# A change to a kernel

A Trainium2 kernel in raw Bass. Each change is traced through the code before it is run; then its result is given, and at the end why.

## The inputs

From the reference program:

~~~python
kernel_name = 'mk_decoder_postln_d1_seqx_r8_9d1c9c'
~~~

The reference program's inputs, by name, type and shape:

~~~text
x: float32 [4, 256, 512]
ctx_4096: float32 [4, 1601, 512]
mask_1x1xSxS2_ff0: float32 [1, 1, 256, 1601]
L0_attn_w_gate: float32 [1376, 512]
L0_attn_w_up: float32 [1376, 512]
L0_attn_w_down: float32 [512, 1376]
L0_xattn_Wq: float32 [4096, 512]
L0_xattn_Wk: float32 [1024, 512]
L0_xattn_Wv: float32 [1024, 512]
L0_xattn_Wo: float32 [512, 4096]
L0_xattn_q_norm_w: float32 [128]
L0_xattn_k_norm_w: float32 [128]
L0_ffn_route_w: float32 [8, 512]
L0_ffn_A: float32 [8, 16, 512]
L0_ffn_Bw: float32 [8, 512, 16]
~~~

## The kernel

This version passes the check below. Parts that the changes do not touch are left out, as marked.

~~~python
from contextlib import ExitStack
from dataclasses import dataclass
import concourse.bass as bass
from concourse import mybir
from concourse.alu_op_type import AluOpType as ALU
ACT = mybir.ActivationFunctionType
F32 = mybir.dt.float32
BF16 = mybir.dt.bfloat16
F32R = mybir.dt.float32r
U32 = mybir.dt.uint32
P = 128
B, S, D = 4, 256, 512
KV = 1601
I = 1376
H, G, HD = 32, 8, 128
E, R = 8, 16
# ... lines 17 to 43 left out
def done(step):
    return AHEAD + 1 + step
# ... lines 46 to 59 left out
    def done(self, ins):
        self.n += 1
        ins.then_inc(self.sem, 1)
    def wait(self, behind=0):
# ... lines 64 to 66 left out
class Chip:
    def __init__(self, nc, ctx):
        self.nc, self.ctx, self.sems, self.small_at = nc, ctx, {}, AT_SMALL
        self.psum = ctx.enter_context(nc.psum_tensor("banks", [P, 8, 512], F32))
# ... lines 71 to 77 left out
    def at(self, name, shape, place, dt=F32):
        return self.nc.alloc_sbuf_tensor_at(name, shape, dt, offset=SBUF_START + 4 * place)
    def small(self, name, shape, dt=F32):
# ... lines 81 to 99 left out
def gate_and_up(chip, abs_s, xT, WgT, WuT, pS, keys):
    sem, psum, raw = chip.sem, chip.psum, chip.raw
# ... lines 102 to 117 left out
    g_ps, u_ps = psum[:, 0:GB, 0:GW], psum[:, GB:2 * GB, 0:GW]
# ... lines 119 to 203 left out
    def tensor(pe):
        pe.wait_ge(pads, 4)
        with pe.Fori(0, TT // 2) as i:
            for s in range(2):
                t = 2 * i + s
                pe.wait_ge(x_lo_done, done(t))
                for m, free, ready in ((0, s_done, g_done), (1, p_done, u_done)):
                    pe.wait_ge(free, done(t - 1))
                    for c in range(CT):
                        pe.wait_ge(w_lo_done, CT * m + c + 1)
                        for b in range(GB):
                            w = slice(b * GW, (b + 1) * GW)
                            last = product(pe, psum[:, GB * m + b, 0:GW], x_hi[:, s, c], x_lo[:, s, c],
# ... lines 217 to 230 left out
def key_banks(chip, s):
    return chip.psum[:, 2 * s:2 * s + 2, :].rearrange("p b n -> p (b n)")
# ... lines 233 to 242 left out
def keys_and_values(chip, abs_s, k_sb, WkT, WvT, ctxT, kS, vS, down):
    sem, psum = chip.sem, chip.psum
# ... lines 245 to 293 left out
    v_ps = psum[:, v_bank:v_bank + NB, :].rearrange("p b n -> p (b n)")
    BODY = 2 * RING
# ... lines 296 to 365 left out
    def scalar(act):
# ... lines 367 to 410 left out
        act.copy(v_sb[:, s % 2, 0:512], psum[:, v_bank, :]).then_inc(v_half_sb, 1)
# ... lines 412 to 414 left out
        act.copy(v_sb[:, s % 2, 512:N], psum[:, v_bank + 1, :]).then_inc(v_sb_done, 1)
# ... lines 416 to 497 left out
        def project(i, s, which, out, blocks=range(NB), first=False):
# ... lines 499 to 544 left out
def down_and_norm(chip, keep, x1T_hi, x1T_lo, x, WdT, pS, x1S, k_sb, queries):
    sem, psum, ident = chip.sem, chip.psum, chip.ident
# ... lines 547 to 572 left out
    def hT_ps(s):
        return psum[:, 3 * s:3 * s + 3, :].rearrange("p b n -> p (b n)")[:, 0:GN]
    def y_ps(s):
        return psum[:, 6 + s, :]
# ... lines 577 to 718 left out
        before, per_trip, trips = own.n, 6, (LAST - FIRST + 1) // 2
# ... lines 720 to 797 left out
def queries(chip, x1T_hi, x1T_lo, WqT, qn, kn, qS, attention):
    sem, psum, ident = chip.sem, chip.psum, chip.ident
    HG = H // G
    W = HG * HD
    BODY = 2 * TT
    TRIPS = G // 2
    LAG = 3
# ... lines 805 to 833 left out
    def upcoming(i, s):
        if not last_trip(i) or s + LAG < TT:
            return s + LAG
        return s + LAG - 1 if TT <= s + LAG - 1 < BODY else None
# ... lines 838 to 883 left out
    def squares(act, i, s):
# ... lines 885 to 887 left out
        for h in range(HG):
            last = act.activation(square[:, s % 2, h * HD:(h + 1) * HD], psum[:, bank(i, s), h * HD:(h + 1) * HD],
# ... lines 890 to 894 left out
    def scalar(act):
        def step(i, s):
            ahead = upcoming(i, s)
            if ahead is not None:
                squares(act, i, ahead)
# ... lines 900 to 903 left out
        for s in range(1, LAG):
            squares(act, 0, s)
        steps(act, step)
    def split_lo(dve, i, r, c):
        dve.wait_ge(w_hi_done, done(CT * (2 * i + r) + c))
        dve.tensor_tensor(w_lo[r][:, c], w_raw[:, r, c], w_hi[r][:, c].bitcast(F32), ALU.subtract
                          ).then_inc(w_lo_done, 1)
    def split_first_lo(dve):
        dve.wait_ge(wn_in, 32)
        dve.scalar_tensor_tensor(w_qk[:], wn[:, 0:1], -float(HD) ** -0.5, wn[:, 1:2], ALU.mult, ALU.mult
                                 ).then_inc(w_qk_done, 1)
        for c in range(CT):
            split_lo(dve, 0, 0, c)
    def vector(dve):
        def norm(i, s):
            n = BODY * i + s
            dve.wait_ge(rstd_done, done(n))
            dve.wait_ge(qT_done, done(n - 4))
            dve.tensor_tensor(q_sb[:, s % 4].rearrange("p (h d) -> p h d", h=HG),
                              psum[:, bank(i, s)].rearrange("p (h d) -> p h d", h=HG),
                              rstd[:, s % TT].unsqueeze(2).to_broadcast((P, HG, HD)), ALU.mult
                              ).then_inc(q_sb_done, 1)
        def turned(i, s):
            n = BODY * i + s
            dve.wait_ge(qT_done, done(n))
            dve.wait_ge(qT_out[s % 4], landed(BODY // 4 * i + s // 4 - 1))
            dve.tensor_scalar(qT_sb[:, s % 4], psum[:, bank(i, s)], w_qk[:, 0:1], None, ALU.mult
                              ).then_inc(qT_sb_done, 1)
        def step(i, s):
            if 1 <= s % TT <= CT and not last_group(i, s):
                split_lo(dve, i + s // TT, 1 - s // TT, s % TT - 1)
            norm(i, s)
            if last_trip(i):
                attention.early["vector"](dve, s - TT)
            turned(i, s)
        dve.wait_ge(w_qk_done, 1)
        steps(dve, step)
    def project(pe, i, s):
        i, s = (i + 1, s - BODY) if s >= BODY else (i, s)
        r, t = s // TT, s % TT
        pe.wait_ge(qT_sb_done, done(BODY * i + s - (4 if last_group(i, s) else TT)))
        for c in range(CT):
            if t == 0:
                pe.wait_ge(w_lo_done, done(CT * (2 * i + r) + c))
            at = slice(t * P, (t + 1) * P)
            last = product(pe, psum[:, bank(i, s)], x1T_hi[:, c, at], x1T_lo[:, c, at], w_hi[r][:, c], w_lo[r][:, c],
                           c == 0, c == CT - 1)
        last.then_inc(q_done, 1)
    def tensor(pe):
        def step(i, s):
            ahead = upcoming(i, s)
            if ahead is not None:
                project(pe, i, ahead)
            pe.wait_ge(q_sb_done, done(BODY * i + s))
            for h in range(HG):
                last = pe.transpose(psum[:, bank(i, s), h * P:(h + 1) * P], q_sb[:, s % 4, h * HD:(h + 1) * HD], ident)
            last.then_inc(qT_done, 1)
            if last_trip(i):
                attention.early["tensor"](pe, s - TT)
        project(pe, 0, 2)
        pe.wait_ge(sem("x1T_lo_done"), done(TT - 1))
        steps(pe, step)
    def open_counts(eng, which):
        if which == "sync":
            begin_dma(eng, *w_in, *qT_out)
        if which == "gpsimd":
            begin(eng, var_done, rstd_done)
        if which == "scalar":
            begin(eng, w_hi_done, ssq_done)
        if which == "vector":
            begin(eng, w_lo_done, q_sb_done, qT_sb_done)
        if which == "tensor":
            begin(eng, q_done, qT_done)
    return Stage(sync, gpsimd, scalar, vector, tensor, {
        "open": open_counts, "first_loads": first_loads, "norm_weights": norm_weights, "project": project,
        "split_first_hi": split_first_hi, "split_first_lo": split_first_lo, "squares": squares})
def attention(chip, mask, qS, kS, vS, oS, output):
    sem, psum, ident, raw = chip.sem, chip.psum, chip.ident, chip.raw
    ITEMS = B * G
    UNITS = 2 * ITEMS
    QT = 4
    QW = QT * P
    SB, SW = 4, 402
# ... lines 987 to 993 stand in the diff
    TRIPS = UNITS // BODY
    AT = {0: 1, 2: 2, 5: 3, 10: 0}
    INVERT_AT = {0: 0, 3: 1, 5: 2, 8: 3}
    BY_VECTOR = sorted((at + 1 + LAG) % NT for at in AT)
    BY_SCALAR = [kt for kt in range(NT) if kt not in BY_VECTOR]
    assert NT * BODY % RING == 0 and KP >= KV + KV % 2
    ends = [0, KP, KP + NT * HD, KP + NT * HD + 2 * QW]
    k_raw, v_raw, q_raw = (raw[:, a:b] for a, b in zip(ends, ends[1:]))
    minus_mask = chip.at("minus_mask", [P, S // P, KP], AT_ABS)
    p_sb = [chip.at("p_even", [P, QT, KP], AT_ABS + S // P * KP), chip.at("p_odd", [P, QT, KP], AT_R1)]
    def pair(name, n, *places):
        return [chip.at(f"{name}{s}", [P, n], place, F32R) for s, place in enumerate(places)]
    k_hi = pair("k_hi", KP, AT_C, AT_R0)
    k_lo = pair("k_lo", KP, AT_C + KP, AT_R0 + KP)
    q_hi = pair("q_hi", 2 * QW, AT_C + 2 * KP, AT_R0 + 2 * KP)
    q_lo = pair("q_lo", 2 * QW, AT_C + 2 * KP + 2 * QW, 48416)
    v_hi = pair("v_hi", NT * HD, 44704, 49440)
    v_lo = pair("v_lo", NT * HD, 46752, AT_R1 + QT * KP)
    pT_hi = chip.at("pT_hi", [P, RING, QW], AT_R1 + 2 * CT * T, F32R)
    pT_lo = chip.at("pT_lo", [P, RING, QW], AT_R1 - RING * QW, F32R)
    o_sb = chip.at("o_sb", [P, 2, QW], 51104)
    t_min = chip.small("t_min", [P, 2 * QT])
# ... lines 1016 to 1022 stand in the diff
    v_hi_done, v_lo_done = sem("v_hi_done"), sem("v_lo_done")
    s_done = sem("s_done_a")
    t_done, e_done, inv_done, p_done = sem("t_done"), sem("e_done"), sem("inv_done"), sem("p_done_a")
    pT_done, pT_lo_done = sem("pT_done"), sem("pT_lo_done")
    pT_hi_act, pT_hi_dve = sem("pT_hi_act"), sem("pT_hi_dve")
    pv_done = sem("pv_done")
    o_done = sem("o_done")
    o_out = [sem(f"o_out{s}") for s in range(2)]
    pool_passed, dve_passed = sem("pool_passed_a"), sem("dve_passed_a")
    o_ps = psum[:, SB + TB, :]
    def banked(ap):
        return ap.rearrange("p (b n) -> p b n", b=SB)
    def rows(kt):
        return P if kt < NT - 1 else KR
    def schedule(eng, position):
        with eng.Fori(0, TRIPS - 1) as i:
            for u in range(BODY):
                for kt in range(NT):
                    position(i, u, kt)
        for u in range(BODY):
            for kt in range(NT):
                position(TRIPS - 1, u, kt)
    def last_trip(i):
        return isinstance(i, int) and i == TRIPS - 1
    def exists(i, u):
        return u < BODY or not last_trip(i)
    def scored(u, kt):
        return (u + 1, AT[kt]) if AT[kt] else (u + 2, 0)
    def transposed(u, kt):
        return (u, kt + LAG) if kt + LAG < NT else (u + 1, kt + LAG - NT)
    def tile(i, u, j):
        return QT * (BODY * i + u) + j
    def key_step(i, u, kt):
        return NT * (BODY * i + u) + kt
    def share_step(i, u, kt, share):
        return len(share) * (BODY * i + u) + share.index(kt)
    KQ = [(k_raw, k_hi, k_lo, slice(0, KP // 2)), (k_raw, k_hi, k_lo, slice(KP // 2, KP)),
          (q_raw, q_hi, q_lo, slice(0, 2 * QW))]
    V = [(v_raw, v_hi, v_lo, slice(0, NT * HD // 2)), (v_raw, v_hi, v_lo, slice(NT * HD // 2, NT * HD))]
    SPLIT_AT = {1: 0, 4: 1, 9: 2}
    def splits(i, u, kt, kq, v):
        if kt not in SPLIT_AT:
            return
        if u % 2 and not last_trip(i):
            kq(2 * i + u // 2 + 2, u // 2 % 2, SPLIT_AT[kt])
        if not u % 2 and SPLIT_AT[kt] < len(V) and not (last_trip(i) and u):
            v(2 * i + u // 2 + 1, (u // 2 + 1) % 2, SPLIT_AT[kt])
    def load_kq(sp, item):
        sp.dma_start(k_raw[:, 0:KV], kS[item % G, :, bass.ds(item // G * KV, KV)]).then_inc(k_in, 16)
        sp.dma_start(q_raw, qS[item]).then_inc(q_in, 16)
    def load_v(sp, item):
        sp.dma_start(v_raw[:, 0:(NT - 1) * HD].rearrange("p (t d) -> p t d", d=HD),
                     vS[bass.ds(item // G * KV, KV - KR), bass.ds(item % G * HD, HD)
                        ].rearrange("(t p) d -> p t d", p=P)).then_inc(v_in, 16)
    def load_last_v(sp, item):
        sp.dma_start(v_raw[0:KR, (NT - 1) * HD:NT * HD],
                     vS[bass.ds(item // G * KV + (KV - KR), KR), bass.ds(item % G * HD, HD)]
                     ).then_inc(v_in, 16)
    def first_loads(sp):
        load_kq(sp, 0)
        for r in range(S // P):
            sp.dma_start(minus_mask[:, r, 0:KV], mask[r * P:(r + 1) * P, :]).then_inc(mask_in, 16)
        load_v(sp, 0)
    def last_v(sp):
        sp.wait_ge(pads, 3)
        load_last_v(sp, 0)
    def sync(sp):
        def load_next_kq(item):
            sp.wait_ge(kq_lo, done(len(KQ) * item - 1))
            load_kq(sp, item)
        def load_next_v(item):
            sp.wait_ge(v_lo_done, done(len(V) * item - 1))
            load_v(sp, item)
            load_last_v(sp, item)
        def position(i, u, kt):
            if kt == 1 and not last_trip(i):
                if u % 2:
                    load_next_v(2 * i + u // 2 + 2)
                else:
                    load_next_kq(2 * i + u // 2 + 2)
# ... lines 1103 to 1108 left out
            if kt == NT - 1:
# ... lines 1110 to 1131 left out
    def early_gpsimd(pool, s):
        if s == -2:
# ... lines 1134 to 1138 left out
            pool.memset(v_raw[P // 2:P, (NT - 1) * HD:NT * HD], 0.0).then_inc(pads, 1)
# ... lines 1140 to 1150 left out
    def gpsimd(pool):
        def position(i, u, kt):
            if kt in INVERT_AT and exists(i, u + 1):
# ... lines 1154 to 1167 left out
    def split_v_hi(act, item, slot, n):
        raw, hi, _, at = V[n]
        act.wait_ge(v_in, landed(2 * item + 1))
        act.wait_ge(pv_done, done(NT * 2 * (item - 1) - 1))
# ... lines 1172 to 1179 left out
        if s == -1:
            act.wait_ge(pads, 3)
            for n in range(len(KQ)):
                split_kq_hi(act, 0, 0, n)
        if 2 <= s < 6:
            exp(act, 0, 0, s - 2)
        if s in (6, 7):
            split_v_hi(act, 0, 0, s - 6)
        if s == 7:
            exp(act, 0, 1, 0)
    def scalar(act):
        def split_p(i, u, kt):
            if kt in BY_VECTOR:
                return
            m, n = NT * u + kt, key_step(i, u, kt)
            act.wait_ge(pT_done, done(n))
            act.wait_ge(pv_done, done(n - RING))
            act.copy(pT_hi[0:rows(kt), m % RING], t_bank(m)[0:rows(kt)]).then_inc(pT_hi_act, 1)
        def kq(item, slot, n):
            split_kq_hi(act, item, slot, n)
        def v(item, slot, n):
            split_v_hi(act, item, slot, n)
        def position(i, u, kt):
            if exists(i, transposed(u, kt)[0]):
                split_p(i, *transposed(u, kt))
            if kt == NT - 1:
                act.wait_ge(pv_done, done(key_step(i, u, kt)))
                act.wait_ge(o_out[u % 2], landed(BODY * i + u // 2 * 2 - 1))
                act.copy(o_sb[:, u % 2], o_ps).then_inc(o_done, 1)
            if kt in AT and exists(i, scored(u, kt)[0]):
                exp(act, i, *scored(u, kt))
            splits(i, u, kt, kq, v)
            if last_trip(i) and u >= BODY - 2:
                output.early["scalar"](act, u - BODY, kt)
        for kt in range(LAG):
            split_p(0, 0, kt)
        for n in range(len(KQ)):
            split_kq_hi(act, 1, 1, n)
        schedule(act, position)
    def subtract_mask(dve, i, u, j, spare=0):
        n = QT * (u % 2) + j
        wait_apart(dve, s_done, done(tile(i, u, j)), dve_passed)
        dve.tensor_tensor_reduce(banked(p_sb[u % 2][:, j]), psum[:, 0:SB, 0:SW],
                                 banked(minus_mask[:, j % 2]), 1.0, 3.4028235e38, ALU.add, ALU.min, t_min[:, n:n + 1]
                                 ).then_inc(t_done, 1)
    def invert(dve, i, u, j):
        n = QT * (u % 2) + j
        dve.wait_ge(e_done, done(tile(i, u, j)))
        dve.reciprocal(p_inv[:, n:n + 1], p_sum[:, n:n + 1]).then_inc(inv_done, 1)
    def early_vector(dve, s):
        if s == 0:
            for n in range(1, len(KQ)):
                raw, hi, lo, at = KQ[n]
                dve.wait_ge(kq_hi, done(n))
                dve.tensor_tensor(lo[0][:, at], raw[:, at], hi[0][:, at].bitcast(F32), ALU.subtract).then_inc(kq_lo, 1)
        if s == 1:
            dve.wait_ge(mask_in, 16 * (S // P))
            dve.tensor_scalar(minus_mask[:, 0, 0:KV], minus_mask[:, 0, 0:KV], -1.0, None, ALU.mult
                              ).then_inc(mask_done, 1)
        if s == 2:
            dve.wait_ge(mask_done, 2)
            dve.wait_ge(pads, 3)
        if 1 < s <= 5:
            subtract_mask(dve, 0, 0, s - 2)
        if 2 < s <= 6:
            invert(dve, 0, 0, s - 3)
        if s == 7:
            subtract_mask(dve, 0, 1, 0)
    def vector(dve):
        def split_p(i, u, kt):
            m, n = NT * u + kt, key_step(i, u, kt)
            if kt in BY_VECTOR:
                dve.wait_ge(pT_done, done(n))
                dve.wait_ge(pv_done, done(n - RING))
                dve.tensor_copy(pT_hi[0:rows(kt), m % RING], t_bank(m)[0:rows(kt)]).then_inc(pT_hi_dve, 1)
                dve.wait_ge(pT_hi_dve, done(share_step(i, u, kt, BY_VECTOR)))
            else:
                dve.wait_ge(pT_hi_act, done(share_step(i, u, kt, BY_SCALAR)))
            dve.tensor_tensor(pT_lo[0:rows(kt), m % RING], t_bank(m)[0:rows(kt)],
                              pT_hi[0:rows(kt), m % RING].bitcast(F32), ALU.subtract).then_inc(pT_lo_done, 1)
# ... lines 1260 to 1268 stand in the diff
        for kt in range(LAG):
            split_p(0, 0, kt)
        schedule(dve, position)
    def score(pe, i, u, j):
        slot, q = u // 2 % 2, slice(QW * (u % 2) + P * j, QW * (u % 2) + P * (j + 1))
        if j == 0 and u % 2 == 0:
            pe.wait_ge(kq_lo, done(len(KQ) * (2 * i + u // 2 + 1) - 1))
        pe.wait_ge(t_done, done(tile(i, u, j) - 1))
        for b in range(SB):
            k = slice(SW * b, SW * (b + 1))
            last = product(pe, psum[:, b, 0:SW], q_hi[slot][:, q], q_lo[slot][:, q],
                           k_hi[slot][:, k], k_lo[slot][:, k], True, True)
        last.then_inc(s_done, 1)
    def early_tensor(pe, s):
        if s == 1:
            pe.wait_ge(sem("qT_sb_done"), done(TT * (G - 1) - 1))
        if 1 <= s < 5:
            score(pe, 0, 0, s - 1)
        if s == 6:
            score(pe, 0, 1, 0)
    def tensor(pe):
        def transpose_p(i, u, kt):
# ... lines 1291 to 1297 stand in the diff
            last.then_inc(pT_done, 1)
        def weigh_values(i, u, kt):
            m, n, slot = NT * u + kt, key_step(i, u, kt), u // 2 % 2
            r, d = rows(kt), slice(HD * kt, HD * (kt + 1))
            if kt == 0:
                pe.wait_ge(v_lo_done, done(len(V) * (2 * i + u // 2 + 1) - 1))
                pe.wait_ge(o_done, done(BODY * i + u - 1))
            pe.wait_ge(pT_lo_done, done(n))
# ... lines 1306 to 1316 stand in the diff
        schedule(pe, position)
    def open_counts(eng, which):
        if which == "sync":
            begin_dma(eng, k_in, q_in, v_in, *o_out)
        if which == "gpsimd":
            begin(eng, v_lo_done, p_done)
        if which == "scalar":
            begin(eng, kq_hi, v_hi_done, e_done, pT_hi_act, o_done)
        if which == "vector":
            begin(eng, kq_lo, t_done, inv_done, pT_hi_dve, pT_lo_done)
        if which == "tensor":
            begin(eng, s_done, pT_done, pv_done)
    return Stage(sync, gpsimd, scalar, vector, tensor, {
        "open": open_counts, "first_loads": first_loads, "last_v": last_v, "gpsimd": early_gpsimd,
        "scalar": early_scalar, "vector": early_vector, "tensor": early_tensor})
def wait_attention_stored(eng, chip):
    for s in range(2):
        eng.wait_ge(chip.sem(f"o_out{s}"), landed(B * H // 2 - 1))
def output_and_experts(chip, oS, x1S, WoT, AT, routeT, BwT, out):
    sem, psum, ident, raw = chip.sem, chip.psum, chip.ident, chip.raw
    QUADS = H // 4
    JOINT = 2 * QUADS
    STEPS = TT * QUADS
    WR, OR = 3, 4
    W = 4 * P
    RING = 3
    LEAD = RING - 1
    w_raw = raw[:, 0:WR * 2 * D].rearrange("p (r h n) -> p r h n", r=WR, h=2)
    o_raw = raw[:, WR * 2 * D:WR * 2 * D + OR * W].rearrange("p (r n) -> p r n", r=OR)
    QUAD_AT = (AT_C, AT_C + 8 * D, AT_ABS, AT_ABS + 8 * D, AT_ABS + 16 * D, 25104, 25104 + 8 * D, 25104 + 16 * D)
    w_hi = [chip.at(f"wo_hi{c}", [P, 4, D], QUAD_AT[c], F32R) for c in range(QUADS)]
    w_lo = [chip.at(f"wo_lo{c}", [P, 4, D], QUAD_AT[c] + 4 * D, F32R) for c in range(QUADS)]
    o_hi = chip.at("o_hi", [P, RING, W], 22032, F32R)
    o_lo = chip.at("o_lo", [P, RING, W], 22032 + RING * W, F32R)
    y1_sb = chip.at("y1_sb", [P, 2, D], 18048)
    y2_sb = chip.at("y2_sb", [P, 2, D], 18048 + 2 * D)
    x2_sb = chip.at("x2_sb", [P, 2, D], 18048 + 4 * D)
    wh_sb = chip.at("wh_sb", [P, 2, E * R], 18048 + 6 * D)
    whT_sb = chip.at("whT_sb", [P, 2, P], 18048 + 6 * D + 2 * P)
    expert_in = chip.at("expert_in", [P, CT, E * R + E], 37392)
    expert_out = chip.at("expert_out", [P, D], 37392 + CT * (E * R + E))
    x1_sb = chip.at("x1_in", [P, 2, D], 47264)
    x2T_sb = chip.at("x2T_sb", [P, 2, D], 47264 + 2 * D)
    out_sb = chip.at("out_sb", [P, 2, D], 47264 + 4 * D)
    stats = chip.small("stats", [P, 2, TT, 6])
    mv = chip.small("mv", [P, 2, TT, 2])
    rstd = chip.small("rstd_f", [P, 2, TT])
    rank = chip.small("rank", [P, E])
    best = chip.small("best", [P, TT])
    ranked = chip.small("ranked", [P, TT, E])
    first = chip.small("first", [P, TT])
    route = chip.small("route", [P, TT, E])
    w_in = [sem(f"wo_in{s}") for s in range(WR)]
    o_in = [sem(f"o_in{s}") for s in range(OR)]
    x1_in, expert_loaded, consts = [sem(f"x1_in{s}") for s in range(2)], sem("expert_loaded"), sem("consts")
    w_hi_done, w_lo_done = sem("wo_hi_done"), sem("wo_lo_done")
    o_hi_done, o_lo_done = sem("o_hi_done"), sem("o_lo_done")
    step_done = sem("step_done")
    chain = sem("chain_f")
    mv_done = [sem(f"mv_done_f{k}") for k in range(2)]
    rstd_done = [sem(f"rstd_done_f{k}") for k in range(2)]
    x2_done = sem("x2_done")
    x2T_done, x2T_sb_done, h_done, wh_done = sem("x2T_done"), sem("x2T_sb_done"), sem("h_done_f"), sem("wh_done")
    whT_done, whT_sb_done, f_done = sem("whT_done"), sem("whT_sb_done"), sem("f_done")
    out_done, out_out = sem("out_done"), [sem(f"out_out{s}") for s in range(2)]
    SUM, NORM, TURN, LOGITS, TURN_BACK, EXPERT, END = range(7)
    def summed(t):
        return JOINT if t < 2 else JOINT + (t - 1) * QUADS
    def phase(n, t):
        return n - summed(t) - (2 if t == 1 else 0)
    def y_bank(t):
        return psum[:, t % 3, :]
    x2T_ps, h_ps, whT_ps, f_ps = (psum[:, 3 + k, :] for k in range(4))
    SLOTS = range(STEPS + END + 1)
    def tile(n):
        return (n % 2, n // 2) if n < JOINT else (n // QUADS, n % QUADS)
    def load_w(sp, n):
        sp.dma_start(w_raw[:, n % WR], cols(WoT)[:, 2 * n:2 * n + 2, :]).then_inc(w_in[n % WR], 16)
    def load_o(sp, n):
        t, c = tile(n)
# ... lines 1397 to 1404 left out
    def sync(sp):
        for s in range(2):
            sp.wait_ge(sem(f"x1_out{s}"), landed(TT // 2 - 1))
        for n in SLOTS:
            if n == 2:
                sp.dma_start(expert_in[:, :, 0:E * R], cols(AT)).then_inc(expert_loaded, 16)
# ... lines 1411 to 1575 left out
def decoder_layer(nc, x, xT, ctxT, mask, WgT, WuT, WdT, WqT, WkT, WvT, WoT, qn, kn, routeT, AT, BwT, out):
# ... lines 1577 to 1582 left out
    with ExitStack() as whole:
# ... lines 1584 to 1588 left out
        output = output_and_experts(chip, oS, x1S, WoT, AT, routeT, BwT, out)
# ... lines 1590 to 1647 left out
def kernel(x, ctx_4096, mask_1x1xSxS2_ff0, L0_attn_w_gate, L0_attn_w_up, L0_attn_w_down, L0_xattn_Wq, L0_xattn_Wk,
# ... lines 1649 to 1652 left out
    def transposed(a, rows):
        return np.ascontiguousarray(np.asarray(a).reshape(rows, -1).T)
    x = np.asarray(x).reshape(T, D)
    arrays = {
# ... lines 1657 to 1670 left out
        "AT": transposed(L0_ffn_A, E * R),
# ... lines 1672 to 1680 left out
~~~

## The check

Each version is built for the chip and then run in the instruction-level simulator with its race detector on. The run must end, and the outputs must be finite and agree with the reference within bounds. A version can fail by a data race, a semaphore race, a deadlock, NaN or inf, wrong values, a read of memory that it has not written, or a refusal by the build. The simulator fills memory that was never written with NaN and refuses most reads of bytes that still belong to an earlier tile.

## Change 1, to the kernel above

~~~diff
--- before.py
+++ after.py
@@ -987,7 +987,7 @@
     KP = SB * SW
     NT = (KV + P - 1) // P
     KR = KV - (NT - 1) * P
-    LAG = 3
+    LAG = 2
     TB = 3
     RING = 4
     BODY = 4
@@ -1016,7 +1016,10 @@
     p_sum = chip.small("p_sum", [P, 2 * QT])
     p_inv = chip.small("p_inv", [P, 2 * QT])
     def t_bank(m):
-        return psum[:, SB + m % (NT * BODY) % TB, :]
+        turn = m % (NT * BODY)
+        return psum[:, SB + (1 if turn == NT * BODY - 1 else turn % TB), :]
+    def t_bank_last(m):
+        return {NT * BODY - 1: 2, 0: 4, 1: 2, 2: 4}.get(m % (NT * BODY), TB)
     mask_in, k_in, q_in, v_in = (sem(name) for name in ("mask_in", "k_in", "q_in", "v_in"))
     pads, mask_done = sem("pads_a"), sem("mask_done")
     kq_hi, kq_lo = sem("kq_hi"), sem("kq_lo")
@@ -1260,9 +1263,12 @@
         def position(i, u, kt):
             if kt in INVERT_AT and exists(i, u + 1):
                 invert(dve, i, u + 1, INVERT_AT[kt])
+            second = (NT * u + kt) % 2
+            if second and exists(i, transposed(u, kt)[0]):
+                split_p(i, *transposed(u, kt))
             if kt in AT and exists(i, scored(u, kt)[0]):
                 subtract_mask(dve, i, *scored(u, kt))
-            if exists(i, transposed(u, kt)[0]):
+            if not second and exists(i, transposed(u, kt)[0]):
                 split_p(i, *transposed(u, kt))
             if last_trip(i) and u >= BODY - 2:
                 output.early["vector"](dve, u - BODY, kt)
@@ -1291,7 +1297,7 @@
             m, n = NT * u + kt, key_step(i, u, kt)
             if kt == 0:
                 pe.wait_ge(p_done, done(tile(i, u, QT - 1)))
-            pe.wait_ge(pT_lo_done, done(n - 1 if m % (NT * BODY) == 0 else n - TB))
+            pe.wait_ge(pT_lo_done, done(n - t_bank_last(m)))
             for j in range(QT):
                 last = pe.transpose(t_bank(m)[0:rows(kt), P * j:P * (j + 1)],
                                     p_sb[u % 2][:, j, P * kt:P * kt + rows(kt)], ident)
@@ -1306,11 +1312,14 @@
             product(pe, o_ps, v_hi[slot][0:r, d], v_lo[slot][0:r, d], pT_hi[0:r, m % RING], pT_lo[0:r, m % RING],
                     kt == 0, kt == NT - 1).then_inc(pv_done, 1)
         def position(i, u, kt):
+            m = NT * u + kt
             if kt in AT and exists(i, scored(u, kt)[0]):
                 score(pe, i, *scored(u, kt))
+            if m % 2 == 0:
+                for ahead in (transposed(u, kt), transposed((m + 1) // NT, (m + 1) % NT)):
+                    if exists(i, ahead[0]):
+                        transpose_p(i, *ahead)
             weigh_values(i, u, kt)
-            if exists(i, transposed(u, kt)[0]):
-                transpose_p(i, *transposed(u, kt))
         pe.wait_ge(sem("qT_sb_done"), done(TT * G - 1))
         for kt in range(LAG):
             transpose_p(0, 0, kt)
~~~

### Trace

1. The hunks in order.
 - `LAG` goes from 3 to 2. It feeds `transposed`, `BY_VECTOR`, `BY_SCALAR` and the preludes `for kt in range(LAG)`.
 - `t_bank` is remapped for turn 51 over PSUM banks 4 to 6, and `t_bank_last` is new.
 - DVE `position`: on odd m, `split_p` moves before `subtract_mask`.
 - PE `transpose_p`: the wait on `pT_lo_done` becomes `done(n - t_bank_last(m))`.
 - PE `position`: on even m two transposes are issued, after `score` and before `weigh_values`.

2. Constants: NT = 13, KR = 65, KP = 1608, NT * BODY = 52, TB = 3, RING = 4, TRIPS = 16. `BY_VECTOR` from AT keys 0, 2, 5, 10 becomes (at + 3) % 13 = 3, 5, 8, 0, sorted [0, 3, 5, 8]. `BY_SCALAR` holds the other nine. Both engines divide the steps by `BY_VECTOR`, the DVE counts them with `share_step`, and each walks m upward by one, so the counts on `pT_hi_act` and `pT_hi_dve` stay in step. The assert 52 % 4 == 0 holds.

3. Do the bank distances match the map? Turns 47 to 51 give offsets 2, 0, 1, 2, 1; turns 0 to 3 of the next trip give 0, 1, 2, 0. Turn 51 last met offset 1 at 49, distance 2. Turn 0 last met offset 0 at 48, distance 4. Turn 1 met offset 1 at 51, distance 2. Turn 2 met offset 2 at 50, distance 4. Turn 3 met offset 0 at turn 0, distance 3. The dictionary holds exactly these. `pT_lo_done` comes after the DVE's last read of the bank, and that read waited on the high copy, ScalarE's or, for `BY_VECTOR`, the DVE's own, so every reader is covered. The bank re-use closes.

4. Are all transposes issued once? The prelude issues m = 0 and 1. Position m = 0 issues 2 and 3, m = 2 issues 4 and 5, and m = 50 issues 52 and 53 (unit 4, kt 0 and 1), which `exists` drops in the last trip. 52 is even, so parity carries between trips. Coverage is complete.

5. Can the pairs deadlock? Transpose m + 3 at even m waits for lo split m. That split is at DVE position m - 2, after `subtract_mask` there, whose score is at PE position m - 2. It also waits for `pv_done` of m - 4, weighed earlier. For turn 51 at m = 48 the wait is split 49, at DVE position 47, needing pv 45. For turn 53 at m = 50 the wait is split 51, at DVE position 49, needing pv 47. Transpose (1, 0) is at position 10 of unit 0 and waits `p_done(tile(i, 1, 3))`; its `invert` is at DVE position 8, its exp at ACT position 5. The inner Pool lines are left out; the printed lines form no cycle.

6. Ring: `pT_hi` slot m % 4 is written after `pv_done(n - RING)` on either writer, and `pT_lo` comes after that. Splits run two ahead, within four slots. Closed.

7. Who overwrites `p_sb`? `subtract_mask(dve, i, u, j)` writes `p_sb[u % 2][:, j]`, all 1608 columns, and its printed wait is `wait_apart(dve, s_done, done(tile(i, u, j)), dve_passed)`. At kt = 10, `scored` gives (u + 2, 0), since `AT[10]` is 0. So at position (u, 10) the DVE writes `p_sb[u % 2][:, 0]`, the buffer of unit u itself. The readers are `pe.transpose(..., p_sb[u%2][:, j, P * kt:P * kt + rows(kt)], ident)` for kt 0 to 12. Question: is transpose (u, 12) ahead of that write?

8. With LAG 3 in the earlier kernel, (u, 12) was issued at kt = 9, before `score` at kt = 10. The `s_done` increment therefore stood behind the last transpose on the PE queue. The Trainium skill says TensorE's matmuls start and complete in program order, so that one wait covered the transposes too.

9. New order, u = 0: m = 10 is even. PE `position(i, 0, 10)` first runs `score(pe, i, 2, 0)`, whose last product does `last.then_inc(s_done, 1)`. Only then come `transposed(0, 10)` = (0, 12) and `transposed(0, 11)` = (1, 0). Transpose (0, 12) with j = 0 reads `p_sb[0][:, 0, 1536:1601]` after the increment.

10. DVE position (0, 10): `second` = 10 % 2 = 0, so `subtract_mask(dve, i, 2, 0)` comes first and split (0, 12) after it. Could an earlier DVE wait cover the transpose? The last split before it is (0, 11), at position 9, which waits `pT_done` for n = 11 only. The `invert` at kt = 8 waits `e_done`. Nothing waits for `pT_done` of step 12 before the write. `wait_apart`'s body is left out, but the count it is given is `s_done`, which does not include the transpose.

11. Does the other direction order them, the transpose waiting for the write? Transpose 12 waits `pT_lo_done` for 12 - 3 = 9, done at DVE position 7. No `t_done` wait stands between the score and the transpose. So the DVE write of `p_sb[0][:, 0]` and the PE read of columns 1536 to 1600 are unordered either way, and both become ready around the end of the score.

12. u = 1: m = 23 is odd at kt = 10. Transpose 25 = (1, 12) was issued at m = 22, kt = 9, before the score, so that unit is ordered. u = 2: m = 36 is even, and transpose 38 = (2, 12) follows `score` of (4, 0) into `p_sb[0]`, the same overlap. In the last trip `exists` drops (4, 0), yet (2, 0) at u = 0 remains. The fault recurs in every trip and first appears in trip 0.

13. Other units' tiles: (u + 1, 1..3) at kt 0, 2, 5 write `p_sb[(u + 1) % 2]`, whose last reader is unit u - 1, with all its transposes issued by kt = 10 of that unit. Those are ordered by later scores. The early score (0, 1, 0) writes the odd buffer before any transpose. These close.

14. Weighing: the bank map, the counts and the progress hold. The write in step 9 to 11 is unordered on every schedule. If it lands first the value would also be wrong, but the race detector meets the unordered pair first. The forecast is a data race on `p_sb` between DVE `tensor_tensor_reduce` for unit u + 2 and the PE transpose of step (u, 12).

Verdict before the run: it fails with a data race (chance of passing: 4 in 100).

### Result

The version failed with a data race.

~~~text
RaceCondition: Single-core race (core 0)
WRITE(p_even_93) without proper synchronization with prior op READ(p_even_93) which is PE instruction #5027, but this WRITE is only synchronized with PE instructions through #5026.
Prior Instruction I-7996 :  PE Matmult wait:S[pT_lo_done]>=R[PE_tmp_7963] out=[dt.float32@banks_set+2048:[[4096, 65], [1, 128]]] in=[dt.float32@ident_49_set:[[128, 128], [1, 128]], dt.float32@p_even_93_set+1536:[[6432, 128], [1, 65]]] start_tensor_calc=True stop_tensor_calc=True is_transpose=True tile_size=(128, 128) tile_position=(0, 0) 
Current Instruction I-4924 : DVE TENSOR_TENSOR_REDUCE_ADD_MIN out=[dt.float32@p_even_93_set:[[6432, 128], [1, 1608]], dt.float32@t_min_110_set:[[8, 128], [1, 1]]] in=[dt.float32@banks_set:[[4096, 128], [512, 4], [1, 402]], dt.float32@minus_mask_92_set:[[3216, 128], [1, 1608]], 340282350000000000000000000000000000000, 1] isa_opcode=174 verify=True op_name=TENSOR_TENSOR_REDUCE_ADD_MIN rd1_en=True subdim=0 shape=CustomDveShape.TTSS imm2=0.0 row=1 perf_max=0 stateful=False 
~~~

## Trying a fix

Steps 9 to 11 found this fault. The message's READ of `p_even_93_set+1536`, 65 columns, is PE instruction #5027, transpose (0, 12). The DVE `TENSOR_TENSOR_REDUCE_ADD_MIN` that writes 1608 columns is ordered only through #5026. The `s_done` increment has to follow that read.

~~~diff
--- before.py
+++ after.py
@@ -1314,10 +1314,10 @@
         def position(i, u, kt):
             m = NT * u + kt
-            if kt in AT and exists(i, scored(u, kt)[0]):
-                score(pe, i, *scored(u, kt))
             if m % 2 == 0:
                 for ahead in (transposed(u, kt), transposed((m + 1) // NT, (m + 1) % NT)):
                     if exists(i, ahead[0]):
                         transpose_p(i, *ahead)
+            if kt in AT and exists(i, scored(u, kt)[0]):
+                score(pe, i, *scored(u, kt))
             weigh_values(i, u, kt)
         pe.wait_ge(sem("qT_sb_done"), done(TT * G - 1))
~~~

At m = 10 and m = 36 the pair now stands before `score`, so `s_done` covers transpose (u, 12) for the write of unit u + 2. No count moves. The new risk is a cycle, but the transposes wait for splits at DVE position m - 1 or earlier and for an `invert` at kt = 8, none of which needs the score of position m. The left-out Pool and output lines keep some doubt. Chance of passing: 86 in 100.

The patched version passed the check.

The run confirms the order. The version was not run on a chip. The patch cures the fault: `s_done` now follows the transposes it must cover. "has to follow that read" is too strong, since a DVE wait reached through `pT_done` would also order the write. Only m = 10 and 36 need the swap. It also puts the score behind the pair at m = 0, 2, 18, 26, 28 and 44, giving up the score's lead there.

## Why change 1 failed

The deciding rule, that a wait covers only what precedes the increment it counts, comes from the code and the message. With `LAG = 3` the last transpose of the unit stood ahead of the kt = 10 score in TensorE's program order, and that order put the read ahead of the `s_done` increment. It was not the only cover: DVE split (u, 12) ran at kt = 9, before the write at kt = 10, and it waits on `pT_hi_act` for a ScalarE copy that waits on `pT_done` for the same transpose. With `LAG = 2`, at m = 10 and 36 the transpose follows the score and the split follows `subtract_mask`, so both covers are gone. Results on a chip could be wrong: the Trainium skill's architecture page calls unsynchronised access by independent engines a real hazard. How often the write overtakes the read was not measured.

The trace in hindsight. Steps 8, 9 and 11 decided it, with step 10's finding that no DVE wait reaches the transpose. Step 10 is false in "waits `pT_done` for n = 11 only": 11 is not in `BY_VECTOR` = [0, 3, 5, 8], so the DVE split waits `pT_hi_act`, and it is the ScalarE copy that waits `pT_done` for 11. Step 12 of the chain stays uncovered all the same. Step 10 also left `wait_apart` open because its body is omitted; the message settles that it adds no cover. Step 5 left the Pool lines unseen; the patched version passed with the same bank map and pairing.

To carry over. When a change shortens a look-ahead or moves reads behind an increment on their engine, check each buffer that the awaited increment lets another engine overwrite. Its last read must still precede that increment, or be covered by another wait that the writer has passed, directly or through a third engine.
